# A change to a kernel

A Trainium2 kernel in raw Bass. Each change is traced through the code before it is run; then its result is given, and at the end why.

## The inputs

From the reference program:

~~~python
kernel_name = 'mk_gps_d1_gnn_r32_85af66'
~~~

The reference program's inputs, by name, type and shape:

~~~text
x: float32 [3125, 256]
src: int32 [50000]
dst: int32 [50000]
L0_gnn_W1: float32 [256, 128]
L0_gnn_b1: float32 [128]
L0_gnn_W2: float32 [128, 256]
L0_gnn_b2: float32 [256]
L0_mix_t: float32 [4]
L0_mix_w_qkv: float32 [256, 384]
L0_mix_mem_kv: float32 [2, 4, 32, 4]
L0_mix_w_out: float32 [128, 256]
L0_mix_b_out: float32 [256]
L0_mix_g_out: float32 [256]
L0_mix_g_pre: float32 [256]
L0_ffn_router_w: float32 [8, 256]
L0_ffn_w1: float32 [8, 256, 256]
L0_ffn_b1: float32 [8, 256]
L0_ffn_w2: float32 [8, 256, 256]
L0_ffn_b2: float32 [8, 256]
~~~

## The kernel

This version passes the check below. Parts that the changes do not touch are left out, as marked.

~~~python
from contextlib import ExitStack
import concourse.bass as bass
from concourse import mybir
ALU = mybir.AluOpType
ACT = mybir.ActivationFunctionType
AX = mybir.AxisListType
F32 = mybir.dt.float32
BF16 = mybir.dt.bfloat16
F16 = mybir.dt.float16
F32R = mybir.dt.float32r
I32 = mybir.dt.int32
P = 128
NODES, DIM, HID, EDGES = 3125, 256, 128, 50000
HEADS, HEAD_DIM, MEM = 4, 32, 4
EXPERTS = 8
W = 5
PT = 125
C = 5
SLOTS = C * W
WINDOWS = NODES // W
# ... lines 21 to 23 left out
STEPS = 1024
CH = STEPS // P
KEYS = SLOTS * W
NO_NODE = 4000
NO_KEY = 1000.0
UNIT = 8
GROUP = 4
UNITS = P // UNIT
PAIR = 2
BUFFERS = 2
SPILLED = CH - BUFFERS
SECOND_ORDER = [*range(SPILLED, CH), *range(SPILLED)]
# ... lines 36 to 48 stand in the diff
    def __init__(self, eng, sem):
        self.eng, self.sem, self.n, self.base = eng, sem, 0, 0
    def did(self, ins):
        ins.then_inc(self.sem, 1)
        self.n += 1
    def wait(self):
        self.eng.wait_ge(self.sem, self.base + self.n)
    def enter(self, i, per):
        self.start, self.per, self.base = self.n, per, i * per
    def leave(self, count):
        assert self.n - self.start == self.per, (self.n - self.start, self.per)
        self.n, self.base = self.start + count * self.per, 0
def gps_layer(nc, x, src, dst, gnn_w1, gnn_b1, gnn_w2, gnn_b2, w_qkv, mem_kv, w_out, b_out, g_out,
              g_pre, router_w, moe_w1, moe_b1, moe_w2, moe_b2, out):
    ctx = ExitStack()
    with ctx:
        def sb(name, shape, dt, scope=ctx):
            return scope.enter_context(nc.sbuf_tensor(name, shape, dt))
        def sem(name):
            return ctx.enter_context(nc.semaphore(name))
        psA, psB, psC, psD = (ctx.enter_context(nc.psum_tensor(f"ps{n}", [P, 1024], F32)) for n in "ABCD")
# ... lines 70 to 75 left out
        acc = sb("acc", [P, SLOTS, DIM], F32)
# ... lines 77 to 100 left out
        with ExitStack() as st:
            used = 0
            def early(name, shape, dt):
                nonlocal used
                size = {F32: 4, I32: 4, F16: 2, BF16: 2}[dt]
# ... lines 106 to 109 left out
            def up_to(offset, name):
                nonlocal used
                assert used <= offset, (name, used, offset)
# ... lines 113 to 121 left out
            prev_dst = early("prev_dst", [P, TCH], I32)
            prev_w = early("prev_w", [P, TCH], I32)
# ... lines 124 to 161 left out
            e_dst = early("e_dst", [P, TCH, P], I32)
            e_src = early("e_src", [P, TCH, P], I32)
            dst_w = early("dst_w", [P, TCH, P], I32)
            src_w = early("src_w", [P, TCH, P], I32)
            src_c = early("src_c", [P, TCH, P], I32)
# ... lines 167 to 170 left out
            xn = early("xn", [P, SLOTS, DIM], F32)
            up_to(COUNTS_AT + 2 * COUNTS_BYTES, "qkv")
            qkv = early("qkv", [P, SLOTS, QKV + 1], F32)
            mix = qkv[:, :, HID:QKV]
        with ExitStack() as st:
            part2 = sb("part2", [P, 2, CH, W * HID], F16, st)
            post = sb("post", [P, W * HID], F32, st)
            aggT = sb("aggT", [P, W, P], F32, st)
            experts_from = st.pop_all()
            hs2 = sb("hs2", [P, SLOTS, 2, HID], F16, st)
            hot = sb("hot", [P, 2, UNIT // PAIR, 2, P, PAIR], BF16, st)
            sum_both = sb("sum_both", [P, 2, 2 * HID], F32, st)
# ... lines 183 to 189 stand in the diff
            sb("before_b2", [P, HS2_BYTES], mybir.dt.uint8, st)
            b2_rows = sb("b2_rows", [P, EXPERTS, DIM], F32, st)
            sb("before_w1", [P, COUNTS_AT - SUMS_BYTES - HS2_BYTES - EXPERTS * DIM * 4], mybir.dt.uint8, st)
            with ExitStack() as late:
                with ExitStack() as raw:
                    w1_raw = sb("w1_raw", [P, EXPERTS, 2, DIM], F32, raw)
                w1_split = sb("w1_split", [P, 2, EXPERTS, 2, DIM], F32R, late)
                with ExitStack() as tokens:
                    rows = sb("rows", [P, C, W, ROW], F32, tokens)
                    tokT = sb("tokT", [P, 2, W * PT], F32, tokens)
# ... lines 200 to 207 stand in the diff
                w2_raw = sb("w2_raw", [P, EXPERTS, 2, DIM], F32, raw)
            w2_lo = sb("w2_lo", [P, EXPERTS, 2, DIM], F32R, st)
            w2_hi = sb("w2_hi", [P, EXPERTS, 2, DIM], F32R, st)
            row_of = sb("row_of", [P, SLOTS], F32, st)
            before = sb("before", [P, P], BF16, st)
            all_ones = sb("all_ones", [P, P], BF16, st)
            member = sb("member", [P, W, EXPERTS], BF16, st)
            members = sb("members", [P, EXPERTS], F32, st)
            passed = sb("passed", [P, EXPERTS], BF16, st)
            region_at = sb("region_at", [P, EXPERTS], F32, st)
            logit = sb("logit", [P, W, EXPERTS], F32, st)
            top = sb("top", [P, W, 8], F32, st)
# ... lines 220 to 223 left out
            pick = sb("pick", [P, 2, W, EXPERTS], F32, st)
            picked = sb("picked", [P, 2, W, EXPERTS], F32, st)
            place_of = sb("place_of", [P, W, EXPERTS], F32, st)
            place_f = sb("place_f", [P, 2, W], F32, st)
            place = sb("place", [P, 2, SLOTS], I32, st)
            upto = sb("upto", [1, EXPERTS, EXPERTS], F32, st)
            tiles_f = sb("tiles_f", [1, EXPERTS], F32, st)
            tiles_i = sb("tiles_i", [1, EXPERTS], I32, st)
            tiles_n = sb("tiles_n", [1, EXPERTS], F32, st)
            tiles_sq = sb("tiles_sq", [1, EXPERTS, EXPERTS], F32, st)
            tiles_end = sb("tiles_end", [1, EXPERTS], F32, st)
            past_e = sb("past_e", [1, MOE_TILES, EXPERTS], F32, st)
            past_n = sb("past_n", [1, MOE_TILES, EXPERTS], F32, st)
            tile_e = sb("tile_e", [1, MOE_TILES], F32, st)
            tile_n = sb("tile_n", [1, MOE_TILES], F32, st)
# ... lines 239 to 254 stand in the diff
        in_x = sem("in_x")
        in_w = sem("in_w")
        in_w1, in_w2 = sem("in_w1"), sem("in_w2")
        vector_done = sem("vector_done")
        scalar_done = sem("scalar_done")
        ident_ok = sem("ident_ok")
        q_ready = sem("q_ready")
        q_spread = sem("q_spread")
        q_used = sem("q_used")
        window_node_hot_ok = sem("window_node_hot_ok")
        sel_ok = sem("sel_ok")
        step_degree_in = sem("step_degree_in")
# ... lines 267 to 323 left out
        weights_in_row = sem("weights_in_row")
# ... lines 325 to 328 left out
        spread = sem("spread")
        tok_transposed = sem("tok_transposed")
        slots_in = [sem(f"slots_in{b}") for b in range(X_BUFS)]
        slots_transposed = sem("slots_transposed")
        slots_high_ok = sem("slots_high_ok")
        slots_low_ok = sem("slots_low_ok")
        in_b2 = sem("in_b2")
        b2_added = sem("b2_added")
        w1_now_ok = sem("w1_now_ok")
        gate_row_ok = sem("gate_row_ok")
        gate_ok = sem("gate_ok")
# ... lines 340 to 350 stand in the diff
        hs_high_ok = sem("hs_high_ok")
        hs_low_ok = sem("hs_low_ok")
        max_ok = sem("max_ok")
        max_in = sem("max_in")
        pow_ok = sem("pow_ok")
        pow_in = sem("pow_in")
        scale_ok = sem("scale_ok")
        second_sums_ok = sem("second_sums_ok")
        second_in = sem("second_in")
        second_ok = sem("second_ok")
        stored = sem("stored")
# ... lines 362 to 364 left out
        TOKEN_PARTS = ((0, 0, W, psA[:, 0:W * P]), (1, 0, 3, psA[:, W * P:8 * P]), (1, 3, W, psC[:, DIM:2 * DIM]))
        LOGITS, RANKS, TOTAL = psC[0:PT, 512:512 + W * EXPERTS], psC[0:PT, 576:576 + W * EXPERTS], psC[0:1, 640:640 + EXPERTS]
        NODE_ORDER = (4, 0, 1, 2, 3)
        def w2_out(d):
            return psB[0:PT, DIM * d:DIM * d + DIM] if d < 4 else psC[0:PT, 0:DIM]
        x_v = x.rearrange("(c p m) f -> p c (m f)", p=PT, m=W)
        acc_v = acc[:, :, :].rearrange("p (c m) f -> p c (m f)", m=W)
        def sum_bank(g, d):
            return (psB[:, 0:512], psB[:, 512:1024], psC[:, 0:512])[g][:, 2 * HID * (d % 2):2 * HID * (d % 2) + 2 * HID]
        def sum_part(part, k, g):
            return part2[:, part, k, 2 * HID * g:2 * HID * g + HID * len(SUM_GROUPS[g])]
        def sum_parts(g):
            return (psB[:, 0:512], psB[:, 512:1024], psC[:, 0:2 * HID])[g].rearrange("p (d q f) -> p d q f", q=2, f=HID)
# ... lines 378 to 380 left out
        def _(sp):
# ... lines 382 to 384 left out
            sp.wait_ge(pads, 3)
            for e_sb, e in ((e_dst, dst), (e_src, src)):
                sp.dma_start(e_sb[:, 0:TCH - 1, :], e[0:full * P].rearrange("(c p e) -> p c e", p=P, e=P)).then_inc(in_edges, 16)
                sp.dma_start(e_sb[0:n_last, TCH - 1, :], e[full * P:(full + n_last) * P].rearrange("(p e) -> p e", e=P)).then_inc(in_edges, 16)
                sp.dma_start(e_sb[n_last:n_last + 1, TCH - 1, 0:tail], e[(full + n_last) * P:EDGES].rearrange("(p e) -> p e", p=1)).then_inc(in_edges, 16)
            ends = dst[0:(EDGES // P) * P].rearrange("(t e) -> t e", e=P)[:, P - 1:P]
            sp.dma_start(prev_dst[1:P, 0:1], ends[0:P - 1, :], allow_slow_non_contiguous=True).then_inc(in_edges, 16)
            for c in range(1, TCH):
                k = P if c < TCH - 1 else TLAST
                sp.dma_start(prev_dst[0:k, c:c + 1], ends[c * P - 1:c * P - 1 + k, :],
                             allow_slow_non_contiguous=True).then_inc(in_edges, 16)
            for lo, hi in ((0, 112), (112, PT)):
                sp.dma_start(acc_v[lo:hi], x_v[lo:hi]).then_inc(in_x, 16)
            loads = [
# ... lines 399 to 404 left out
                (b1_all[:, :], gnn_b1.rearrange("(a f) -> a f", a=1).to_broadcast([P, HID])),
                (b2_all[:, :], gnn_b2.rearrange("(a f) -> a f", a=1).to_broadcast([P, DIM])),
                (bout_all[:, :], b_out.rearrange("(a f) -> a f", a=1).to_broadcast([P, DIM])),
                (gout_all[:, :], g_out.rearrange("(a f) -> a f", a=1).to_broadcast([P, DIM])),
# ... lines 409 to 413 left out
            for to, frm in loads:
                sp.dma_start(to, frm).then_inc(in_w, 16)
            assert len(loads) == 14
            sp.wait_ge(zeros_ok, 1)
            sp.wait_ge(in_x, 32)
            for e in range(EXPERTS + 1):
                size = REGION if e < EXPERTS else SLOT
                run = 136
                sp.dma_start(slots[REGION * e:REGION * e + size, :].rearrange("(p s) f -> p (s f)", p=P).rearrange("p (a b) -> p a b", b=run),
                             zeros[:, 0:run].unsqueeze(1).to_broadcast([P, size * ROW // P // run, run])).then_inc(zeroed, 16)
            for k in range(SPILLED):
                if k == 1:
                    sp.wait_ge(acc_mixed, C)
                    sp.dma_start(w2_raw[:, :, :, :].rearrange("p e k f -> p (e k) f"), moe_w2.rearrange("e (k p) f -> p (e k) f", p=P)).then_inc(in_w2, 16)
                sp.wait_ge(counts_ok, UNITS * (k + 1))
                sp.dma_start(kept[k], counts[:, k % BUFFERS].rearrange("p s j -> p (s j)")).then_inc(kept_ok[k], 16)
            for k in range(SPILLED):
                sp.wait_ge(kept_ok[k], 16)
                sp.wait_ge(summed, SG * (CH + k + 1))
                sp.dma_start(counts[:, (SPILLED + k) % BUFFERS].rearrange("p s j -> p (s j)"),
                             kept[k]).then_inc(back_ok[k], 16)
            sp.wait_ge(summed, SG * (2 * CH - 1))
# ... lines 436 to 462 stand in the diff
        def _(pool):
            pool.memset(e_dst[:, TCH - 1, :], NO_NODE).then_inc(pads, 1)
            pool.memset(e_src[:, TCH - 1, :], 0).then_inc(pads, 1)
            pool.memset(prev_dst[:, :], 0).then_inc(pads, 1)
            pool.memset(zeros[:, :], 0).then_inc(zeros_ok, 1)
            kw = dict(allow_small_or_imprecise_dtypes=True)
            pool.iota(t_of[:, :], [[P, TCH]], base=0, channel_multiplier=1, **kw).then_inc(consts, 1)
            pool.iota(iota_s[:, :], [[1, STEPS]], base=0, channel_multiplier=0, **kw).then_inc(consts, 1)
            pool.iota(t_of16[:, :], [[P, TCH]], base=0, channel_multiplier=1, **kw).then_inc(consts, 1)
            pool.iota(s_of[:, :], [[P, CH]], base=0, channel_multiplier=1, **kw).then_inc(consts, 1)
            pool.iota(ident_row[:, :], [[1, P]], base=0, channel_multiplier=0, **kw).then_inc(consts, 1)
            pool.iota(ident_col[:, :], [[0, 1]], base=0, channel_multiplier=1, **kw).then_inc(consts, 1)
            pool.iota(iota_j[:, :, :], [[1, P], [0, PAIR]], base=0, channel_multiplier=0, **kw).then_inc(consts, 1)
            pool.memset(ones16[:, :], 1.0).then_inc(consts, 1)
# ... lines 477 to 482 stand in the diff
                pool.wait_ge(place_ok, c + 1)
                for d in range(W):
                    for j in range(2):
# ... lines 486 to 497 stand in the diff
        @block.vector
        def _(v):
            st = Steps(v, vector_done)
            v.wait_ge(in_edges, IN_EDGES)
            v.wait_ge(consts, CONSTS)
            st.did(v.tensor_scalar(dst_w[:], e_dst[:], 1.0 / W, -0.4, ALU.mult, ALU.add))
            st.did(v.tensor_scalar(src_w[:], e_src[:], 1.0 / W, -0.4, ALU.mult, ALU.add))
            st.did(v.tensor_scalar(prev_w[:], prev_dst[:], 1.0 / W, -0.4, ALU.mult, ALU.add))
            v.tensor_scalar(ident[:], ident_row[:], ident_col[:], None, ALU.is_equal).then_inc(ident_ok, 1)
            st.did(v.tensor_scalar(diag[:], ident_row[:], ident_col[:], 1.0 / P, ALU.is_equal, ALU.mult))
            st.wait()
            st.did(v.scalar_tensor_tensor(q_r[:], dst_w[:], -float(W), e_dst[:], ALU.mult, ALU.add))
            st.did(v.tensor_tensor(q_wt[:], dst_w[:], t_of[:, :].unsqueeze(2).to_broadcast([P, TCH, P]), ALU.add))
            st.did(v.scalar_tensor_tensor(src_d[:], src_w[:], -float(W), e_src[:], ALU.mult, ALU.add))
# ... lines 512 to 515 left out
            st.did(v.scalar_tensor_tensor(q_b[:], src_c[:], -float(PT), src_w[:], ALU.mult, ALU.add))
            st.did(v.scalar_tensor_tensor(src_slot[:], src_c[:], float(W), src_d[:], ALU.mult, ALU.add))
# ... lines 518 to 520 left out
            st.did(v.scalar_tensor_tensor(q_key[:], src_slot[:], float(W), q_r[:], ALU.mult, ALU.add))
# ... lines 522 to 524 left out
            v.nop().then_inc(q_ready, 1)
            v.wait_ge(in_x, 32)
            for n in range(SLOTS):
                st.did(v.bn_stats(stats[0:PT, n, :], acc[0:PT, n, :]))
            v.wait_ge(q_spread, 1)
            v.tensor_tensor(outside[:], psA[:], iota_s[:], ALU.not_equal).then_inc(q_used, 1)
# ... lines 531 to 534 left out
            v.scalar_tensor_tensor(key, outside[:].rearrange("p (g s) -> p g s", s=PAIR), NO_KEY,
                                   psC[:].rearrange("p (g s) -> p g s", s=PAIR), ALU.mult, ALU.add).then_inc(q_used, 1)
            v.wait_ge(q_spread, 4)
            v.tensor_copy(brow, psD[:].rearrange("p (g s) -> p g s", s=PAIR)).then_inc(q_used, 1)
# ... lines 539 to 549 left out
            for n in range(SLOTS):
                v.tensor_scalar(xn[0:PT, n, :], acc[0:PT, n, :], mv[0:PT, n, 0:1], rstd[0:PT, n:n + 1],
# ... lines 552 to 562 left out
            for d in range(W):
                v.tensor_scalar(r_hot[:, d, :], r_in[:], float(d), None, ALU.is_equal).then_inc(window_node_hot_ok, 1)
# ... lines 565 to 575 left out
            def hot_unit(slot, column):
                pairs = UNIT // PAIR
                val = places[:, column // PAIR:column // PAIR + pairs].rearrange("p g w s -> p (g w) s")
                v.tensor_tensor(hot[:, slot].rearrange("p g w n s -> p (g w) n s"), iota_j[:, :, :].unsqueeze(1).to_broadcast([P, 2 * pairs, P, PAIR]),
                                val.unsqueeze(2).to_broadcast([P, 2 * pairs, P, PAIR]), ALU.is_equal).then_inc(hot_ready, 1)
            qv = qkv[0:PT, :, 0:HID].rearrange("p n (h d) -> p n h d", h=HEADS)
            qr = qred[0:PT, :].rearrange("p (n h) -> p n h", h=HEADS)
            def q_block(c):
                sl = slice(W * c, W * c + W)
                return qv[:, sl], qr[:, sl], qr[:, sl].unsqueeze(3).to_broadcast([PT, W, HEADS, HEAD_DIM])
# ... lines 586 to 593 left out
            def block_done(c):
# ... lines 595 to 597 left out
                v.tensor_tensor(h, h, dinv[0:PT, W * c:W * c + W].unsqueeze(2).to_broadcast([PT, W, HID]), ALU.mult).then_inc(hs_ok, 1)
# ... lines 599 to 604 left out
            def add_xn(c):
                a = acc[0:PT, W * c:W * c + W, :]
                v.tensor_tensor(a, a, xn[0:PT, W * c:W * c + W, :], ALU.add).then_inc(xn_free, 1)
            def add_b2(c):
                a = acc[0:PT, W * c:W * c + W, :]
                v.wait_ge(xn_free, c + 1)
                v.tensor_tensor(a, a, b2_all[0:PT, :].unsqueeze(1).to_broadcast([PT, W, DIM]), ALU.add).then_inc(acc_xn_ok, 1)
            def add_mix(c):
# ... lines 613 to 618 left out
                a = acc[0:PT, W * c:W * c + W, :]
# ... lines 620 to 651 left out
            def make_scale(layer):
                st.did(v.tensor_reduce(hs_max[0:PT, 0:1], hs_max[0:PT, 1:C + 1], AX.X, ALU.max))
                st.wait()
                v.nop().then_inc(max_ok, 1)
                v.wait_ge(max_in, layer + 1)
                st.did(v.tensor_reduce(top_hs[:, 0:1], psD[0:1, 768:768 + PT], AX.X, ALU.max))
# ... lines 658 to 660 left out
                bits = top_hs[:, :].bitcast(I32)
                st.did(v.tensor_scalar(bits[:, 1:2], bits[:, 0:1], 0xFF << 23, None, ALU.bitwise_and))
                st.wait()
                st.did(v.tensor_scalar(bits[:, 2:3], bits[:, 1:2], -1.0, float((2 * 127 + 14) << 23), ALU.mult, ALU.add))
                st.did(v.tensor_scalar(bits[:, 3:4], bits[:, 1:2], float((14 - 7) << 23), None, ALU.subtract))
                st.wait()
                v.nop().then_inc(pow_ok, 1)
                v.wait_ge(pow_in, layer + 1)
                st.did(v.tensor_copy(scale[:, :], psD[:, 896:898]))
                st.wait()
                v.nop().then_inc(scale_ok, 1)
            def hs_low(c, n):
                v.wait_ge(hs_high_ok, n + 1)
                v.scalar_tensor_tensor(hs2[0:PT, bass.ds(W * c, W), 1, :], hs[0:PT, bass.ds(W * c, W), :], scale[0:PT, 0:1],
                                       hs2[0:PT, bass.ds(W * c, W), 0, :], ALU.mult, ALU.subtract).then_inc(hs_low_ok, 1)
            v.wait_ge(attention_pe, 2)
            kv_ = qkv[0:PT, :, HID:2 * HID]
            for c in range(C):
                kc = kv_[:, W * c:W * c + W, :]
                v.tensor_tensor(kc, kc, psA[0:PT, 256:256 + HID].unsqueeze(1).to_broadcast([PT, W, HID]), ALU.subtract).then_inc(k_sub, 1)
            v.nop().then_inc(attention_dve, 1)
# ... lines 682 to 704 left out
            v.tensor_copy(wr[:], psD[:, 0:2 * EXPERTS].rearrange("p (k e) -> p k e", k=2)).then_inc(router_ok, 1)
            v.tensor_copy(eb1[:], psD[:, 128:128 + 2 * EXPERTS]).then_inc(router_ok, 1)
            v.wait_ge(attention_pe, 5)
            v.tensor_copy(wmix[:], psB[:, 256:256 + DIM]).then_inc(attention_dve, 1)
            for g, (n0, tiles) in enumerate(TILE_GROUPS):
                v.wait_ge(attended, g + 1)
                v.tensor_tensor(mix[0:PT, n0:n0 + tiles, :], (psC, psB)[g % 2][0:PT, 0:DIM * tiles].rearrange("p (t f) -> p t f", f=DIM),
                                bout_all[0:PT, :].unsqueeze(1).to_broadcast([PT, tiles, DIM]), ALU.add).then_inc(attended_ok, 1)
# ... lines 713 to 716 left out
            v.nop().then_inc(merge_used, 1)
            v.nop().then_inc(hs_ok, 1)
# ... lines 719 to 731 left out
            for layer in range(2):
# ... lines 733 to 766 left out
                if layer == 0:
                    for c in range(C):
                        v.wait_ge(hs_ok, c + (C + 1))
                        dv = dinv[0:PT, W * c:W * c + W].unsqueeze(2).to_broadcast([PT, W, HID])
                        v.wait_ge(merged, c + 1)
                        v.scalar_tensor_tensor(post_v, (psD, psA)[c % 2][0:PT, 0:W * HID].rearrange("p (d f) -> p d f", d=W), scale[0:PT, 1:2],
                                               hs[0:PT, W * c:W * c + W, :], ALU.mult, ALU.add).then_inc(merge_used, 1)
                        v.wait_ge(merge_used, c + 2)
                        st.did(v.tensor_tensor(post_v, post_v, dv, ALU.mult))
                        st.wait()
                        st.did(v.tensor_tensor(post_v, post_v, b1_all[0:PT, :].unsqueeze(1).to_broadcast([PT, W, HID]), ALU.add))
                        st.wait()
                        v.scalar_tensor_tensor(hs[0:PT, bass.ds(W * c, W), :], post_v, 0.0, dv, ALU.max, ALU.mult).then_inc(hs_ok, 1)
                        v.wait_ge(hs_ok, c + (C + 2))
                        st.did(v.tensor_reduce(hs_max[0:PT, bass.ds(c + 1, 1)], hs[0:PT, bass.ds(W * c, W), :].rearrange("p d f -> p (d f)"),
                                               AX.X, ALU.max))
                    st.wait()
                    make_scale(1)
# ... lines 785 to 791 stand in the diff
            st.did(v.memset(passed[:], 0.0))
            st.did(v.tensor_tensor(upto[:], ident_row[0:1, 0:EXPERTS].unsqueeze(1).to_broadcast([1, EXPERTS, EXPERTS]),
                                   ident_row[0:1, 0:EXPERTS].unsqueeze(2).to_broadcast([1, EXPERTS, EXPERTS]), ALU.is_le))
            v.wait_ge(w_hi_ok, 2)
            v.tensor_tensor(w1_split[:, 0], w1_raw[:], w1_split[:, 1].bitcast(F32), ALU.subtract).then_inc(w_lo_ok, 1)
            st.wait()
            def router(c):
                v.wait_ge(logit_in, c + 1)
                st.did(v.tensor_copy(logit[0:PT], LOGITS.rearrange("p (n e) -> p n e", e=EXPERTS)))
                st.wait()
                for d in range(W):
# ... lines 803 to 807 left out
                st.wait()
                for j in range(2):
                    st.did(v.tensor_tensor(pick[0:PT, j], ident_row[0:PT, 0:EXPERTS].unsqueeze(1).to_broadcast([PT, W, EXPERTS]),
                                           topi[0:PT, :, j:j + 1].to_broadcast([PT, W, EXPERTS]), ALU.is_equal))
                st.wait()
                v.tensor_tensor(member[0:PT], pick[0:PT, 0], pick[0:PT, 1], ALU.add).then_inc(member_ok, 1)
                v.wait_ge(prob_exp, c + 1)
                st.did(v.tensor_scalar(gap[0:PT], odds[0:PT], 1.0, None, ALU.add))
                st.wait()
                st.did(v.reciprocal(share[0:PT, 0], gap[0:PT]))
                st.wait()
# ... lines 819 to 826 stand in the diff
                v.wait_ge(rank_in, c + 1)
                st.did(v.tensor_tensor(place_of[0:PT], RANKS.rearrange("p (n e) -> p n e", e=EXPERTS),
                                       region_at[0:PT].unsqueeze(1).to_broadcast([PT, W, EXPERTS]), ALU.add))
                st.did(v.tensor_reduce(members[0:PT], member[0:PT].rearrange("p n e -> p e n"), AX.X, ALU.add))
                st.wait()
                v.tensor_tensor(passed[0:PT], passed[0:PT], members[0:PT], ALU.add).then_inc(members_ok, 1)
                st.did(v.tensor_tensor(picked[0:PT], pick[0:PT], place_of[0:PT].unsqueeze(1).to_broadcast([PT, 2, W, EXPERTS]), ALU.mult))
                st.wait()
                st.did(v.tensor_reduce(place_f[0:PT], picked[0:PT], AX.X, ALU.add))
                st.wait()
                v.tensor_copy(place[0:PT, :, W * c:W * c + W], place_f[0:PT]).then_inc(place_ok, 1)
            st.wait()
            for c in range(C):
                a = acc[0:PT, W * c:W * c + W, :]
                tok = rows[0:PT, c]
# ... lines 842 to 863 left out
                v.tensor_tensor(a, a, tok[:, :, 0:DIM], ALU.add).then_inc(acc_tok_ok, 1)
# ... lines 865 to 875 left out
            st.did(v.tensor_tensor(tiles_sq[:], upto[:], tiles_n[:, :].unsqueeze(1).to_broadcast([1, EXPERTS, EXPERTS]), ALU.mult))
# ... lines 877 to 879 left out
            st.did(v.tensor_tensor(past_e[:], tiles_end[:, :].unsqueeze(1).to_broadcast([1, MOE_TILES, EXPERTS]),
                                   ident_row[0:1, 0:MOE_TILES].unsqueeze(2).to_broadcast([1, MOE_TILES, EXPERTS]), ALU.is_le))
            st.wait()
            st.did(v.tensor_reduce(tile_e[:], past_e[:], AX.X, ALU.add))
            st.did(v.tensor_tensor(past_n[:], past_e[:], tiles_n[:, :].unsqueeze(1).to_broadcast([1, MOE_TILES, EXPERTS]), ALU.mult))
            st.wait()
            v.tensor_scalar(tab_e[:], tile_e[:], EXPERTS - 1.0, None, ALU.min).then_inc(table_ok, 1)
            st.did(v.tensor_reduce(tile_n[:], past_n[:], AX.X, ALU.add))
            st.wait()
            st.did(v.tensor_tensor(tile_n[:], ident_row[0:1, 0:MOE_TILES], tile_n[:], ALU.subtract))
            st.did(v.tensor_scalar(tile_at_r[:], tile_e[:], float(REGION), None, ALU.mult))
            st.wait()
# ... lines 892 to 897 stand in the diff
                    n = t + 2
                    v.wait_ge(slots_high_ok, n + 1)
                    if n >= 2:
                        v.wait_ge(upped, 2 * n - 2)
                    v.tensor_tensor(xT_lo[:, n % 2], psA[:, 512 * (n % 2):512 * (n % 2) + 512].rearrange("p (k s) -> p k s", k=2),
# ... lines 903 to 912 stand in the diff
                    v.wait_ge(hidden_high_ok, n + 1)
                    v.tensor_tensor(h_lo[:, n % 2], g_sb[:, n % 2], h_hi[:, n % 2].bitcast(F32), ALU.subtract).then_inc(hidden_low_ok, 1)
                if t >= 0:
                    v.wait_ge(gate_ok, t + 1)
                    if t == 0:
# ... lines 918 to 937 stand in the diff
            for q, ps in ((q_wt, psA), (q_r, psB), (q_key, psC), (q_b, psD)):
                for half in range(2):
                    for c in range(TCH):
                        k = P if c < TCH - 1 else TLAST
                        m = pe.matmul(ps[:, 512 * half:512 * half + 512], q[0:k, c, :], tile_at[0:k, c, 512 * half:512 * half + 512],
                                      start=(c == 0), stop=(c == TCH - 1))
                m.then_inc(q_spread, 1)
            pe.wait_ge(q_used, 1)
            for k in range(CH):
                for c in range(TCH):
                    n = P if c < TCH - 1 else TLAST
# ... lines 949 to 972 left out
            def project(n):
# ... lines 974 to 979 left out
                for k in range(2):
                    m = pe.matmul(psC[0:PT, 512 * (n % 2):512 * (n % 2) + 512], xnT[:, n % 2, k, :], wcat[:, k, :], start=(k == 0), stop=(k == 1))
# ... lines 982 to 994 left out
            for n in range(SLOTS):
# ... lines 996 to 1000 left out
                if n >= FIRST:
                    for j in range(2):
                        g = 2 * (n - FIRST) + j
                        build(g, j, (n - FIRST) % 2, (psA, psD)[(n - FIRST) % 2])
            def spread_scale(layer):
                pe.wait_ge(max_ok, layer + 1)
                pe.transpose(psD[0:1, 768:768 + PT], hs_max[0:PT, 0:1], ident[0:PT, 0:PT]).then_inc(max_in, 1)
                pe.wait_ge(pow_ok, layer + 1)
                pe.matmul(psD[:, 896:898], ones_row[:, :], top_hs[:, 2:4], start=True, stop=True).then_inc(pow_in, 1)
# ... lines 1010 to 1030 left out
            def q_transposes(g):
# ... lines 1032 to 1034 left out
                for t in range(tiles):
                    m = pe.transpose(psD[:, 512 * (g % 2) + PT * t:512 * (g % 2) + PT * t + PT], qkv[0:PT, n0 + t, 0:HID], ident[0:PT, 0:PT])
                m.then_inc(q_transposed, 1)
            for k in range(2):
                pe.transpose(psD[:, EXPERTS * k:EXPERTS * k + EXPERTS], rw_nat[:, P * k:P * k + P], ident[0:EXPERTS, 0:EXPERTS])
            pe.transpose(psD[:, 128:128 + 2 * EXPERTS], eb1_nat[:], ident[0:2 * EXPERTS, 0:2 * EXPERTS]).then_inc(router_in, 1)
# ... lines 1041 to 1044 left out
            for g, (n0, tiles) in enumerate(TILE_GROUPS):
# ... lines 1046 to 1050 left out
                for t in range(tiles):
                    m = pe.matmul((psC, psB)[g % 2][0:PT, DIM * t:DIM * t + DIM], qT[:, g % 2, PT * t:PT * t + PT], wmix[:], start=True, stop=True)
                m.then_inc(attended, 1)
            SUM_LIST = [(g, a, d) for g, ds in enumerate(SUM_GROUPS) for a in range(SLOTS) for d in ds]
            def add_sum(buf, i, nth):
                g, a, d = SUM_LIST[i]
                first, last = d == SUM_GROUPS[g][0], d == SUM_GROUPS[g][-1]
# ... lines 1058 to 1063 left out
                if a == SLOTS - 1 and last:
                    m.then_inc(summed, 1)
            def merge(c, used, ps=psD):
                pe.wait_ge(merge_used, used)
                for lo, hi in ((0, 512), (512, W * HID)):
                    for k in range(CH):
                        for part in range(2):
                            m = pe.matmul(ps[0:PT, lo:hi], sel[:, k, bass.ds(PT * c, PT)], part2[:, part, k, lo:hi],
                                          start=(k == 0 and part == 0), stop=(k == CH - 1 and part == 1))
                m.then_inc(merged, 1)
            pe.wait_ge(consts, 9)
            pe.nop().then_inc(second_in, 1)
            pe.wait_ge(attended_ok, len(TILE_GROUPS))
            for layer in range(2):
                if layer == 0:
                    for k in range(CH):
                        pe.wait_ge(counts_ok, UNITS * (k + 1))
                        due = 0
                        for j in range(2 * UNITS if k < CH - 1 else 0):
                            g = 2 * UNITS * (k + 1) + j
                            build(g, j, j // 2 % 2, (psA, psD)[j // 2 % 2])
# ... lines 1085 to 1091 left out
                    for c in range(C):
                        merge(c, max(c, 1), (psD, psA)[c % 2])
# ... lines 1094 to 1101 left out
            def merge_transposed(c):
                if c:
                    pe.wait_ge(second_sums_ok, 2 * c)
                for d in range(W):
                    o = psD[:, PT * d:PT * d + PT] if d < 4 else psD[:, 512:512 + PT]
# ... lines 1107 to 1124 left out
            def token_transposes(c):
# ... lines 1126 to 1128 left out
                for j in range(2 * W):
                    if j == 8:
                        pe.wait_ge(second_ok, W * min(c + 1, C - 1) + 1)
                    o = psA[:, P * j:P * j + PT] if j < 8 else psC[:, DIM + P * (j - 8):DIM + P * (j - 8) + PT]
                    m = pe.transpose(o, rows[0:PT, c, j % W, P * (j // W):P * (j // W) + P], ident[0:PT, 0:PT])
# ... lines 1134 to 1143 left out
            def ranks(c):
                pe.wait_ge(member_ok, c + 1)
                pe.matmul(RANKS, before[0:PT, 0:PT], member[0:PT, :, :].rearrange("p n e -> p (n e)"), start=True, stop=False, skip_group_check=True)
                if c:
                    pe.wait_ge(members_ok, c)
                    pe.matmul(RANKS.rearrange("p (n e) -> p n e", e=EXPERTS), all_ones[0:PT, 0:PT], passed[0:PT, :].unsqueeze(1).to_broadcast([PT, W, EXPERTS]),
                              start=False, stop=False, skip_group_check=True)
                for d in range(W - 1):
                    m = pe.matmul(RANKS[:, EXPERTS * (d + 1):].rearrange("p (n e) -> p n e", e=EXPERTS), all_ones[0:PT, 0:PT],
                                  member[0:PT, d:d + 1, :].to_broadcast([PT, W - 1 - d, EXPERTS]), start=False, stop=d == W - 2, skip_group_check=True)
# ... lines 1154 to 1173 left out
            def expert_of(n):
                return pe.value_load(tab_e[0:1, n:n + 1], min_val=0, max_val=EXPERTS - 1)
            for t in range(-2, MOE_TILES):
                if t + 2 < MOE_TILES:
                    n = t + 2
                    pe.wait_ge(slots_in[n % X_BUFS], 16 * (n // X_BUFS + 1))
                    if n >= 2:
                        pe.wait_ge(slots_low_ok, n - 1)
                    for q in range(2):
                        for k in range(2):
                            at = 512 * (n % 2) + SLOT * k + P * q
                            m = pe.transpose(psA[:, at:at + P], xs[:, n % X_BUFS, q, P * k:P * k + P], ident[:, :])
                    m.then_inc(slots_transposed, 1)
                if 0 <= t + 1 < MOE_TILES:
# ... lines 1188 to 1199 left out
                if t >= 0:
                    e = expert_of(t)
                    pe.wait_ge(hidden_low_ok, t + 1)
                    if t >= 2:
                        pe.wait_ge(y_ok, 2 * t - 2)
                    for q in range(2):
                        o = (psC, psD)[q][:, 512 * (t % 2):512 * (t % 2) + DIM]
                        for i, (a, b) in enumerate(THREE):
                            for k in range(2):
                                m = pe.matmul(o, (h_hi, h_lo)[a][:, t % 2, k, P * q:P * q + P],
                                              (w2_hi, w2_lo)[b][:, bass.ds(e, 1), k, :].rearrange("p a f -> p (a f)"), start=(i == 0 and k == 0), stop=(i == 2 and k == 1))
                        m.then_inc(down, 1)
        @block.scalar
        def _(act):
# ... lines 1214 to 1227 left out
            def take_counts(unit):
# ... lines 1229 to 1233 left out
                act.copy(counts[:, k % BUFFERS, UNIT * u:UNIT * u + UNIT, :].rearrange("p (h s) j -> p h (s j)", h=2),
                         (psA, psD)[unit % 2][:, :].rearrange("p (h x) -> p h x", h=2)[:, :, 0:GROUP * KEYS]).then_inc(counts_ok, 1)
            xn_copy(0)
            for n in range(SLOTS):
# ... lines 1238 to 1240 left out
                act.copy(hs[0:PT, n, :], psC[0:PT, 512 * (n % 2):512 * (n % 2) + HID]).then_inc(projected_h_ok, 1)
                act.activation(qkv[0:PT, n, 0:QKV], psC[0:PT, 512 * (n % 2) + HID:512 * (n % 2) + 512], ACT.Copy,
# ... lines 1243 to 1257 left out
            def hs_high(layer):
                act.wait_ge(scale_ok, layer + 1)
                with act.Fori(0, C) as c:
                    act.activation(hs2[0:PT, bass.ds(W * c, W), 0, :], hs[0:PT, bass.ds(W * c, W), :], ACT.Copy, scale=scale[0:PT, 0:1]).then_inc(hs_high_ok, 1)
# ... lines 1262 to 1267 left out
            for g, (n0, tiles) in enumerate(TILE_GROUPS):
# ... lines 1269 to 1271 left out
                act.copy(qT[:, g % 2, 0:PT * tiles], psD[:, 512 * (g % 2):512 * (g % 2) + PT * tiles]).then_inc(q_transposed_ok, 1)
# ... lines 1273 to 1305 left out
            def agg_copy(c):
                act.wait_ge(merged, C + c + 1)
                act.wait_ge(second_in, c + 1)
                act.copy(aggT[:, 0:4, 0:PT], psD[:, 0:4 * PT].rearrange("p (d q) -> p d q", d=4)).then_inc(second_sums_ok, 1)
                act.copy(aggT[:, 4, 0:PT], psD[:, 512:512 + PT]).then_inc(second_sums_ok, 1)
# ... lines 1311 to 1342 left out
            for t in range(-2, MOE_TILES):
                if t + 2 < MOE_TILES:
# ... lines 1345 to 1349 left out
                    e = act.value_load(tab_e[0:1, n:n + 1], min_val=0, max_val=EXPERTS - 1)
                    act.copy(w1_now[:, n % 2], w1_split[:, :, bass.ds(e, 1), :, :].rearrange("p s a k f -> p s (a k) f")).then_inc(w1_now_ok, 1)
                    sa.did(act.copy(bias_now[:, n % 2, :], eb1[:, bass.ds(2 * e, 2)]))
                    sa.wait()
                if 0 <= t + 1 < MOE_TILES:
# ... lines 1355 to 1366 left out
_OUTS = [((NODES, DIM), 'float32')]
def kernel(**inputs):
# ... lines 1369 to 1374 left out
    for name in _INS:
        a = _np.ascontiguousarray(inputs[name])
        arrays[f"in_{name}_dram"] = a
        args.append(nc.dram_tensor(f"in_{name}_dram", a.shape, _mybir.dt.from_np(a.dtype), kind="ExternalInput").ap())
    for i, (shape, dtype) in enumerate(_OUTS):
        dt = _mybir.dt.from_np(_np.dtype(dtype))
        args.append(nc.dram_tensor(f"out_{i}_dram", shape, dt, kind="ExternalOutput").ap())
# ... lines 1382 to 1385 left out
~~~

## The check

Each version is built for the chip and then run in the instruction-level simulator with its race detector on. The run must end, and the outputs must be finite and agree with the reference within bounds. A version can fail by a data race, a semaphore race, a deadlock, NaN or inf, wrong values, a read of memory that it has not written, or a refusal by the build. The simulator fills memory that was never written with NaN and refuses most reads of bytes that still belong to an earlier tile. The race detector takes semaphore waits and drains, with what follows from them, as order. Queue order serves between TensorE's matmuls and transposes, except in the row-tile case below; on another engine it does not order a compute instruction's write after an earlier compute instruction's read, whatever the distance. It also counts as data races, when nothing orders them, two engines on one PSUM bank and 32-partition quadrant, reads included; two matmuls from different row tiles of one tiling mode into one bank and quadrant; and two Pool instructions in which different Q7 cores both read or both write the same 16 partitions, the cores being counted from each operand's start partition. A wait on an engine's compute instruction covers its earlier compute instructions. Most reads of SBUF or PSUM bytes last written under another tensor's name are refused, padding included.

## Change 1, to the kernel above

~~~diff
--- before.py
+++ after.py
@@ -36,13 +36,14 @@
 SUM_GROUPS = ((0, 1), (2, 3), (4,))
 SG = len(SUM_GROUPS)
 QKV = 3 * HID
-ROW = DIM + 2 * EXPERTS
+ROW = DIM + EXPERTS + 8
 SLOT = 256
 REGION = -(-NODES // SLOT) * SLOT
 MOE_TILES = (2 * NODES + EXPERTS * (SLOT - 1)) // SLOT
-X_BUFS = 4
-SKIP = 8191
-assert SKIP >= 2 * NODES
+X_BUFS = 6
+SKIP = 4095
+assert SKIP >= NODES
+Y_BUFS = 3
 assert EDGE_TILES + WINDOWS - 1 <= STEPS and SLOTS * PT == NODES
 TILE_GROUPS = [(n, min(4, SLOTS - n)) for n in range(0, SLOTS, 4)]
 class Steps:
@@ -183,7 +184,6 @@
             counts = sb("counts", [P, BUFFERS, P, KEYS], F16, st)
             counts5 = counts[:, :, :, :].rearrange("p r s (a d) -> p r a d s", d=W)
         slots = nc.dram_tensor("expert_slots", [EXPERTS * REGION + SLOT, ROW], F32).ap()
-        expert_out = nc.dram_tensor("expert_out", [2 * NODES, DIM], F32).ap()
         kept = nc.dram_tensor("kept_counts", [SPILLED, P, P * KEYS], F16).ap()
         W_BYTES = EXPERTS * 2 * DIM * 4
         with ExitStack() as st:
@@ -200,8 +200,6 @@
                 xs = sb("xs", [P, X_BUFS, 2, ROW], F32, late)
                 w1_now = sb("w1_now", [P, 2, 2, 2, DIM], F32R, late)
                 xT_lo = sb("xT_lo", [P, 2, 2, SLOT], F32R, late)
-            with ExitStack() as last:
-                back = sb("back", [P, C, 2, W * DIM], F32, last)
             LATE = 2 * W_BYTES + C * W * ROW * 4 + 2 * W * PT * 4
             sb("before_w2", [P, LATE], mybir.dt.uint8, st)
             with ExitStack() as raw:
@@ -239,16 +237,20 @@
             tile_at_r = sb("tile_at_r", [1, MOE_TILES], F32, st)
             tab_e = sb("tab_e", [1, MOE_TILES], I32, st)
             tab_r = sb("tab_r", [1, MOE_TILES], I32, st)
+            other_e = sb("other_e", [1, 2, MOE_TILES], F32, st)
+            landed_f = sb("landed_f", [1, -(-MOE_TILES // Y_BUFS) * Y_BUFS], F32, st)
+            tab_landed = sb("tab_landed", [1, 2, MOE_TILES], I32, st)
+            no_row = sb("no_row", [P, 1], I32, st)
             bias_now = sb("bias_now", [P, 2, 2], F32, st)
             gate = sb("gate", [P, 2, 2], F32, st)
-            to_row = sb("to_row", [P, 3, 2], I32, st)
+            to_row = sb("to_row", [P, Y_BUFS, 2], I32, st)
         experts_from.close()
         with ExitStack() as st:
             xT_hi = sb("xT_hi", [P, 2, 2, SLOT], F32R, st)
             g_sb = sb("g_sb", [P, 2, 2, SLOT], F32, st)
             h_hi = sb("h_hi", [P, 2, 2, SLOT], F32R, st)
             h_lo = sb("h_lo", [P, 2, 2, SLOT], F32R, st)
-            y = sb("y", [P, 3, 2, DIM], F32, st)
+            y = sb("y", [P, Y_BUFS, 2, DIM], F32, st)
         pads = sem("pads")
         consts = sem("consts")
         in_edges = sem("in_edges")
@@ -340,11 +342,11 @@
         upped = sem("upped")
         down = sem("down")
         y_ok = sem("y_ok")
-        returned = [sem(f"returned{b}") for b in range(3)]
-        back_in = [sem(f"back_in{c}") for c in range(C)]
-        out_ready = sem("out_ready")
+        added = [sem(f"added{b}") for b in range(Y_BUFS)]
+        no_row_ok = sem("no_row_ok")
+        may_add = sem("may_add")
+        tab_landed_ok = sem("tab_landed_ok")
         acc_tok_ok = sem("acc_tok_ok")
-        first_back_ok = sem("first_back_ok")
         merged = sem("merged")
         merge_used = sem("merge_used")
         hs_ok = sem("hs_ok")
@@ -436,27 +438,35 @@
             sp.dma_start(w1_raw[:, :, :, :].rearrange("p e k f -> p (e k) f"), moe_w1.rearrange("e (k p) f -> p (e k) f", p=P)).then_inc(in_w1, 16)
             sp.dma_start(b2_rows[:, :, :].rearrange("p e f -> p (e f)"),
                          moe_b2.rearrange("(a e) f -> a (e f)", a=1).to_broadcast([P, EXPERTS * DIM])).then_inc(in_b2, 16)
+            out_v = out.rearrange("(c p m) f -> p c (m f)", p=PT, m=W)
+            for c in range(C):
+                sp.wait_ge(acc_tok_ok, c + 1)
+                for lo, hi in ((0, 112), (112, PT)):
+                    sp.dma_start(out_v[lo:hi, c], acc_v[lo:hi, c]).then_inc(stored, 16)
             sp.wait_ge(table_ok, 2)
             sp.wait_ge(spread, 16 * 2 * SLOTS)
-            for n in range(MOE_TILES):
+            def load_slots(n):
                 at = sp.value_load(tab_r[0:1, n:n + 1], min_val=0, max_val=EXPERTS * REGION)
                 if n >= X_BUFS:
                     sp.wait_ge(slots_transposed, n - X_BUFS + 1)
                     sp.wait_ge(gate_ok, n - X_BUFS + 1)
                     sp.wait_ge(gate_row_ok, n - X_BUFS + 1)
                 sp.dma_start(xs[:, n % X_BUFS], slots[bass.ds(at, SLOT), :].rearrange("(p q) f -> p q f", q=2)).then_inc(slots_in[n % X_BUFS], 16)
-            for b in range(3):
-                sp.wait_ge(returned[b], 32 * ((MOE_TILES - b + 2) // 3))
-            back_v = expert_out.rearrange("(j c p m) f -> p c j (m f)", j=2, p=PT, m=W)
-            out_v = out.rearrange("(c p m) f -> p c (m f)", p=PT, m=W)
-            for c in range(C):
-                for lo, hi in ((0, 112), (112, PT)):
-                    sp.dma_start(back[lo:hi, c], back_v[lo:hi, c]).then_inc(back_in[c], 16)
-            for c in range(C):
-                sp.wait_ge(out_ready, c + 1)
-                for lo, hi in ((0, 112), (112, PT)):
-                    sp.dma_start(out_v[lo:hi, c], acc_v[lo:hi, c]).then_inc(stored, 16)
-            sp.wait_ge(stored, 32 * C)
+            for n in range(X_BUFS - 1):
+                load_slots(n)
+            sp.wait_ge(tab_landed_ok, 2)
+            for t in range(MOE_TILES):
+                if t + X_BUFS - 1 < MOE_TILES:
+                    load_slots(t + X_BUFS - 1)
+                sp.wait_ge(added[t % Y_BUFS], 16 + 32 * (t // Y_BUFS))
+                backs = range(1, min(t, Y_BUFS - 1) + 1)
+                landed = [sp.value_load(tab_landed[0:1, back - 1, t:t + 1], min_val=16, max_val=16 + 32 * MOE_TILES) for back in backs]
+                for back, value in zip(backs, landed):
+                    sp.wait_ge(added[(t - back) % Y_BUFS], value)
+                    sp.nop()
+                sp.nop().then_inc(may_add, 1)
+            for b in range(Y_BUFS):
+                sp.wait_ge(added[b], 16 + 32 * len(range(b, MOE_TILES, Y_BUFS)))
         IN_W = 16 * 14
         IN_EDGES = 16 * 10
         @block.gpsimd
@@ -477,6 +487,8 @@
             pool.memset(ones_row[:, :], 1.0).then_inc(consts, 1)
             pool.wait_ge(summed, SG * 2 * CH)
             pool.iota(row_of[:, :].rearrange("p (c m) -> p c m", m=W), [[PT * W, C], [1, W]], base=-SKIP, channel_multiplier=W, **kw).then_inc(consts, 1)
+            pool.iota(landed_f[:, :].rearrange("p (a b) -> p a b", b=Y_BUFS), [[32, -(-MOE_TILES // Y_BUFS)], [0, Y_BUFS]], base=0, channel_multiplier=0, **kw).then_inc(consts, 1)
+            pool.memset(no_row[:, :], SKIP).then_inc(no_row_ok, 1)
             pool.wait_ge(zeroed, 16 * (EXPERTS + 1))
             for c in range(C):
                 pool.wait_ge(weights_in_row, 2 * c + 2)
@@ -486,12 +498,18 @@
                         n = W * c + d
                         pool.indirect_dma_start(slots[:, :], bass.IndirectOffsetOnAxis(place[0:PT, j, n:n + 1], 0), rows[0:PT, c, d, :],
                                                 None).then_inc(spread, 16)
+            pool.wait_ge(no_row_ok, 1)
+            pool.wait_ge(stored, 32 * C)
+            for b in range(Y_BUFS):
+                pool.indirect_dma_start(out[:, :], bass.IndirectOffsetOnAxis(no_row[0:PT, 0:1], 0), acc[0:PT, b, :], None,
+                                        bounds_check=NODES - 1, oob_is_err=False, compute_op=ALU.add).then_inc(added[b], 16)
             for t in range(MOE_TILES):
+                pool.wait_ge(may_add, t + 1)
                 pool.wait_ge(gate_row_ok, t + 1)
                 for q in range(2):
                     pool.wait_ge(y_ok, 2 * t + q + 1)
-                    pool.indirect_dma_start(expert_out[:, :], bass.IndirectOffsetOnAxis(to_row[:, t % 3, q:q + 1], 0), y[:, t % 3, q, :], None,
-                                            bounds_check=2 * NODES - 1, oob_is_err=False).then_inc(returned[t % 3], 16)
+                    pool.indirect_dma_start(out[:, :], bass.IndirectOffsetOnAxis(to_row[:, t % Y_BUFS, q:q + 1], 0), y[:, t % Y_BUFS, q, :], None,
+                                            bounds_check=NODES - 1, oob_is_err=False, compute_op=ALU.add).then_inc(added[t % Y_BUFS], 16)
         CONSTS = 9
         FIRST = 9
         assert FIRST + P // UNIT == SLOTS
@@ -785,7 +803,7 @@
                     st.did(v.tensor_scalar(second_scale[0:PT, :], dinv[0:PT, :], scale[0:PT, 1:2], None, ALU.mult))
                     with v.Fori(0, C) as c:
                         hs_low(c, c + C)
-            v.wait_ge(consts, CONSTS + 1)
+            v.wait_ge(consts, CONSTS + 2)
             st.did(v.tensor_scalar(before[:], ident_row[:], ident_col[:], None, ALU.is_gt))
             st.did(v.tensor_scalar(all_ones[:], ident_row[:], 0.0, 1.0, ALU.mult, ALU.add))
             st.did(v.tensor_scalar(region_at[:], ident_row[:, 0:EXPERTS], float(REGION), None, ALU.mult))
@@ -819,8 +837,7 @@
                 st.did(v.tensor_tensor(share[0:PT, 1], odds[0:PT], share[0:PT, 0], ALU.mult))
                 st.wait()
                 st.did(v.tensor_tensor(picked[0:PT], pick[0:PT], share[0:PT].unsqueeze(3).to_broadcast([PT, 2, W, EXPERTS]), ALU.mult))
-                v.scalar_tensor_tensor(rows[0:PT, c, :, DIM + EXPERTS:ROW], pick[0:PT, 1], float(NODES),
-                                       row_of[0:PT, W * c:W * c + W].unsqueeze(2).to_broadcast([PT, W, EXPERTS]), ALU.mult, ALU.add).then_inc(weights_in_row, 1)
+                v.tensor_copy(rows[0:PT, c, :, DIM + EXPERTS:ROW], row_of[0:PT, W * c:W * c + W].unsqueeze(2).to_broadcast([PT, W, ROW - DIM - EXPERTS])).then_inc(weights_in_row, 1)
                 st.wait()
                 v.tensor_tensor(rows[0:PT, c, :, DIM:DIM + EXPERTS], picked[0:PT, 0], picked[0:PT, 1], ALU.add).then_inc(weights_in_row, 1)
             def slot_places(c):
@@ -892,6 +909,17 @@
             st.did(v.scalar_tensor_tensor(tile_at_r[:], tile_n[:], float(SLOT), tile_at_r[:], ALU.mult, ALU.add))
             st.wait()
             v.tensor_scalar(tab_r[:], tile_at_r[:], float(EXPERTS * REGION), None, ALU.min).then_inc(table_ok, 1)
+            st.did(v.memset(other_e[:], 1.0))
+            st.wait()
+            for back in range(1, Y_BUFS):
+                st.did(v.tensor_tensor(other_e[:, back - 1, back:MOE_TILES], tile_e[:, back:MOE_TILES], tile_e[:, 0:MOE_TILES - back], ALU.not_equal))
+            st.wait()
+            for back in range(1, Y_BUFS):
+                st.did(v.tensor_scalar(other_e[:, back - 1, :], other_e[:, back - 1, :], 32.0, None, ALU.mult))
+            st.wait()
+            for back in range(1, Y_BUFS):
+                v.scalar_tensor_tensor(tab_landed[:, back - 1, back:MOE_TILES], landed_f[:, 0:MOE_TILES - back], 16.0, other_e[:, back - 1, back:MOE_TILES],
+                                       ALU.add, ALU.add).then_inc(tab_landed_ok, 1)
             v.wait_ge(table_ok, 2)
             for t in range(-2, MOE_TILES):
                 if t + 2 < MOE_TILES:
@@ -903,10 +931,9 @@
                                     xT_hi[:, n % 2].bitcast(F32), ALU.subtract).then_inc(slots_low_ok, 1)
                 if t >= 0:
                     e = v.value_load(tab_e[0:1, t:t + 1], min_val=0, max_val=EXPERTS - 1)
-                    if t >= 3:
-                        v.wait_ge(returned[t % 3], 32 * (t // 3))
-                    v.tensor_scalar(to_row[:, t % 3, :], xs[:, t % X_BUFS, :, bass.ds(e + (DIM + EXPERTS), 1)].rearrange("p q a -> p (q a)"), float(SKIP), None,
-                                    ALU.add).then_inc(gate_row_ok, 1)
+                    if t >= Y_BUFS:
+                        v.wait_ge(added[t % Y_BUFS], 16 + 32 * (t // Y_BUFS))
+                    v.tensor_scalar(to_row[:, t % Y_BUFS, :], xs[:, t % X_BUFS, :, DIM + EXPERTS], float(SKIP), None, ALU.add).then_inc(gate_row_ok, 1)
                     v.tensor_copy(gate[:, t % 2, :], xs[:, t % X_BUFS, :, bass.ds(DIM + e, 1)].rearrange("p q a -> p (q a)")).then_inc(gate_ok, 1)
                 if 0 <= t + 1 < MOE_TILES:
                     n = t + 1
@@ -918,20 +945,11 @@
                         v.wait_ge(in_b2, 16)
                     for q in range(2):
                         v.wait_ge(down, 2 * t + q + 1)
-                        v.tensor_tensor(y[:, t % 3, q, :], (psC, psD)[q][:, 512 * (t % 2):512 * (t % 2) + DIM],
+                        v.tensor_tensor(y[:, t % Y_BUFS, q, :], (psC, psD)[q][:, 512 * (t % 2):512 * (t % 2) + DIM],
                                         b2_rows[:, bass.ds(e, 1), :].rearrange("p a f -> p (a f)"), ALU.add).then_inc(b2_added, 1)
                     for q in range(2):
                         v.wait_ge(b2_added, 2 * t + q + 1)
-                        v.tensor_scalar(y[:, t % 3, q, :], y[:, t % 3, q, :], gate[:, t % 2, q:q + 1], None, ALU.mult).then_inc(y_ok, 1)
-            for c in range(C):
-                a = acc_v[0:PT, c]
-                v.wait_ge(acc_tok_ok, c + 1)
-                v.wait_ge(back_in[c], 32)
-                v.tensor_tensor(a, a, back[0:PT, c, 0], ALU.add).then_inc(first_back_ok, 1)
-            for c in range(C):
-                a = acc_v[0:PT, c]
-                v.wait_ge(first_back_ok, c + 1)
-                v.tensor_tensor(a, a, back[0:PT, c, 1], ALU.add).then_inc(out_ready, 1)
+                        v.tensor_scalar(y[:, t % Y_BUFS, q, :], y[:, t % Y_BUFS, q, :], gate[:, t % 2, q:q + 1], None, ALU.mult).then_inc(y_ok, 1)
         @block.tensor
         def _(pe):
             pe.wait_ge(q_ready, 1)
~~~

### Trace

1. The hunks, in order.
 - Constants: `ROW = DIM + EXPERTS + 8`, `X_BUFS` 4 to 6, `SKIP` 8191 to 4095, new `Y_BUFS = 3`.
 - DRAM `expert_out` and SBUF `back` go.
 - New `other_e`, `landed_f`, `tab_landed`, `no_row`; `to_row` and `y` are sized by `Y_BUFS`.
 - Semaphores `returned`, `back_in`, `out_ready`, `first_back_ok` go; `added`, `no_row_ok`, `may_add`, `tab_landed_ok` come.
 - SP stores `acc` to `out` early, then loads slots five ahead and paces Pool by `may_add`.
 - Pool gets an iota, a memset, three dummy adds, and accumulating scatters into `out`.
 - Vector: `consts` wait `CONSTS + 2`, row number by `tensor_copy`, the landed table, `added` waits, final adds removed.

2. Constants. ROW is 256+8+8 = 272, as before, so the zero fill (3328·272/128/136 = 52 runs) stands. MOE_TILES = (6250+2040)//256 = 32. `row_of` is node-4095. A real slot gives 0..3124 after `+ SKIP`; a zeroed slot gives 4095, above `bounds_check=NODES - 1`, so it is dropped. The single column `DIM + EXPERTS` is written by the copy of 8 columns with increment `weights_in_row`, and Pool waits for `2 * c + 2`.

3. Space. `xs` is 6·2·272·4 = 13056 bytes, `w1_now` 8192, `xT_lo` 4096, together 25344. They lie over `rows` (27200), and `LATE` still skips 64968 bytes, so nothing shifts behind them. The small tables add 256+132+256+4 bytes before padding. The full total needs left-out lines and cannot be formed; `y` and `to_row` keep their sizes.

4. Does the longer `xs` meet a live `rows`? Its first load follows `sp.wait_ge(spread, 16 * 2 * SLOTS)`, `table_ok` 2 and `acc_tok_ok` 5, so the scatters and vector reads of `rows` are over. The PE transposes of `rows` feed the logits that the table needs. `w1_now` moves to bytes 13056..21248, inside `rows` chunks 2 and 3; the ACT waits before its copy are in left-out lines 1345-1349. Its old range 8704..16896 already reached chunk 3, and `xT_lo` is written after `slots_high_ok`, hence after a slot load. No printed line shows a race.

5. New tables: who writes before the read? `landed_f` is written by Pool's eleventh `consts` increment, and vector waits for 9+2 = 11. As a [11,3] pattern with steps 32 and 0 it holds 32·(i//3), 33 elements. `other_e` is memset whole, then waited. back=1 writes columns 1..31, back=2 writes 2..31. In-place multiply by 32 comes after `st.wait()`, and another wait stands before `tab_landed`. `tab_landed` is written for columns back..31; SP reads column t only for `back <= min(t, 2)`. At t=1 it reads [0,1], at t=2 [0,2] and [1,2], at t=31 both. All are written. The reads follow `sp.wait_ge(tab_landed_ok, 2)`. The values are 16+32k or 48+32k, at most 368, inside the declared range.

6. `no_row` is memset to 4095 in all partitions, and Pool waits `no_row_ok` 1 before the dummies. Their indices are all out of bounds, so they write nothing and bring each `added[b]` to 16. They read `acc[0:PT, b, :]`, last written by vector before `acc_tok_ok`; SP waits for that, its DMAs give `stored` 10·16 = 160, and Pool waits 160. The read is ordered.

7. Do the plain stores of `out` and the adds collide? `pool.wait_ge(stored, 32 * C)` is the full count of all ten stores and precedes every add. Is `acc` final at that time? The removed tail waited for the same `acc_tok_ok` and then only added the two expert parts, so it is.

8. Two accumulating DMAs on one row of `out` lose an addition if they overlap, as the Trainium skill's DMA page says. Within tile t, q=0 and q=1 belong to one expert, so node rows are distinct; repeated indices are only the dropped 4095. Two tiles of one expert are distinct too. Different experts may share a node. Step t of SP:
 - t=0: `added[0]` ≥ 16, no backs, `may_add` 1.
 - t=1: `added[1]` ≥ 16; back 1: `added[0]` ≥ 16 for the same expert, 48 for another. 48 means both halves of tile 0 landed.
 - t=2: `added[2]` ≥ 16, then tiles 1 and 0.
 - t=10: `added[1]` ≥ 16+32·3 = 112, so tile 7 landed; back 1 is tile 9 on `added[0]`, 112 or 144; back 2 is tile 8 on `added[2]`, 80 or 112.
 - t=31: `added[1]` ≥ 336, tile 28 landed.
 Tiles at distance 4 or more were settled by earlier steps. Every pair of different experts is ordered. Tail tiles have `tile_e` 8 and zero slots, so write nothing.

9. Can an unrelated increment meet one of these waits? While SP waits for `added[t % 3]`, tile t is not yet issued, and its predecessor on that semaphore was issued only after the one before it had landed. The reached value is the whole sum. For the same-expert value, that count was already waited for in step t-back, so partial increments from tile t-back do not matter. Vector's `16 + 32 * (t // Y_BUFS)`, 48 at t=3, likewise needs both halves of tile t-3, and tile t needs `gate_row_ok` t+1 first. That wait also frees `to_row` and `y` of the slot, DMA reads included. Final counts are 16+32·(11, 11, 10), which matches 32 tiles.

10. Deadlock? Vector iteration t needs slot tile t+2, issued by SP at step t-3. That needs step t-4 finished, at most the landing of tile t-5, whose `y_ok` came in vector iteration t-5. SP's reuse waits for n=t+2 ask for counts t-3, reached by iteration t-4. Vector's wait for tile t-3 needs step t-3, thus tile t-4 landed, whose `y_ok` is from iteration t-4. At the start tiles 0..4 load unconditionally and tile 5 at step 0; n=6 at step 1 needs gates of tile 0 only, and iteration 0 needs tile 2 only. The last load is t=26, n=31. SP's earlier wait for `acc_tok_ok` hangs on vector work whose loads are all issued before it. No cycle is found.

11. Operand legality. Accumulate is issued from GpSimd, as the DMA page demands, in fp32 without a cast. `xs[..., DIM + EXPERTS]` gives [128,2], matching `to_row[:, slot, :]`. Semaphore waits against a loaded register are new; the Trainium skill does not say how the builder takes them, and the nops keep such waits apart. Removed waits on `returned` and `back_in` leave with their increments.

12. Weighing. No fault follows from printed lines. The riskiest access is the overlapping accumulation into `out`; `sp.wait_ge(added[(t - back) % Y_BUFS], value)` closes it, with `stored` before it. Remaining risk lies in the unseen space total, the builder's view of register waits, and a detector that might treat scatters coarsely. The forecast is a pass.

Verdict before the run: it passes the check (chance of passing: 79 in 100).

### Result

The version passed the check. It also gave the right result on a Trainium2 chip.

## Why change 1 passed

A near version failed with a data race:

~~~text
RaceCondition: Single-core race (core 0)
WRITE(xs) without proper synchronization with prior op READ(rows) that updates added0 to 16, but this WRITE only waited on added0 >= 0. Both are SDMA packets (numbered per (queue, engine) ring, over the whole run, in the order their producers registered them): prior is packets on SWDGE queue 0 (qPoolDynamic) engines 10,11,12,13,14 (#50 on engine 0); current is packets on HWDGE queue of SP (qSPDynamicHW) engines 0,1,2,3,4,5,6,7,8,9,10,11,12,13,14,15 (#60 on engine 0): different DMA queues, and nothing but a waited semaphore orders packets across queues. Remedy: wait the earlier DMA's semaphore  [cut]
[cut]
~~~

From that version to this one (the hunks that bear on the fault; 4 others are left out):

~~~diff
--- before.py
+++ after.py
@@ -488,11 +502,8 @@
             pool.wait_ge(stored, 32 * C)
             for b in range(Y_BUFS):
-                pool.indirect_dma_start(out[:, :], bass.IndirectOffsetOnAxis(no_row[0:PT, 0:1], 0), rows[0:PT, 0, 0, 0:DIM], None,
+                pool.indirect_dma_start(out[:, :], bass.IndirectOffsetOnAxis(no_row[0:PT, 0:1], 0), acc[0:PT, b, :], None,
                                         bounds_check=NODES - 1, oob_is_err=False, compute_op=ALU.add).then_inc(added[b], 16)
-            pool.wait_ge(tab_landed_ok, 2)
             for t in range(MOE_TILES):
-                for back in range(1, min(t, Y_BUFS - 1) + 1):
-                    landed = pool.value_load(tab_landed[0:1, back - 1, t:t + 1], min_val=16, max_val=16 + 32 * MOE_TILES)
-                    pool.wait_ge(added[(t - back) % Y_BUFS], landed)
+                pool.wait_ge(may_add, t + 1)
                 pool.wait_ge(gate_row_ok, t + 1)
                 for q in range(2):
~~~

The easiest place to break was the source of the three dummy adds. They are issued after `pool.wait_ge(stored, 32 * C)`. SP meanwhile runs `load_slots` for tiles 0 to 4 after `table_ok`, `spread` and `acc_tok_ok`, with no wait on `added`. `xs` starts where `rows` starts, so its buffer 0 covers the bytes of `rows[0:PT, 0, 0, 0:DIM]`.

The near version read exactly that slice. The message names it: WRITE(xs) by SP's queue against READ(rows) "that updates added0 to 16", with "added0 >= 0" waited. SP waits for `spread`, which covers the scatters out of `rows` but not a later dummy.

This version reads `acc[0:PT, b, :]`. It is last written before `acc_tok_ok`, is stored by DMAs counted in `stored`, and no printed line writes it afterwards. Its bytes are not shared with `xs`. The first five loads still wait for no `added` value, so the changed source removes this race, not the new pacing.

The deciding rule is in the message and the DMA page: nothing but a waited semaphore orders DMAs on different queues. The DMA page says that one queue does not order its DMAs either, so the adds into `out`, all issued by Pool, need waits too: `sp.wait_ge(added[(t - back) % Y_BUFS], value)` before `may_add` orders tiles of different experts. The chip run gave the right result too.

The trace in hindsight. Step 6 decided the place where the near version failed: the dummies "read `acc[0:PT, b, :]`". It ordered the earlier write, and step 7 added that `acc` is final by then. Step 4, listing the readers of `rows`, did not say why the dummies must stay off it. Steps 8 and 9 recount correctly: 112 at tile 10, 336 at tile 31, final tile counts 11, 11 and 10. Step 4 rested on left-out ACT waits, step 3 on an unseen space total, and step 11 guessed at the purpose of the nops. The pass settles the space total, the legality of register waits and the detector's view of the scatters.

To carry over. When a DMA is added only to raise a semaphore, treat its source as a real read: check which later tensor reuses those bytes and whether that tensor's first DMA write waits for the new DMA's semaphore.
